# A change to a kernel

A Trainium2 kernel in raw Bass. Each change is traced through the code before it is run; then its result is given, and at the end why.

## The inputs

From the reference program:

~~~python
kernel_name = 'mk_conv_seq_d2_conv_nchw256_44b6dc'
~~~

The reference program's inputs, by name, type and shape:

~~~text
x: float32 [4, 256, 56, 56]
L0_conv_w_theta: float32 [128, 256]
L0_conv_b_theta: float32 [128]
L0_conv_w_phi: float32 [128, 256]
L0_conv_b_phi: float32 [128]
L0_conv_w_g: float32 [128, 256]
L0_conv_b_g: float32 [128]
L0_conv_w_rec: float32 [256, 128]
L0_conv_b_rec: float32 [256]
L0_conv_bn_gamma: float32 [256]
L0_conv_bn_beta: float32 [256]
L0_conv_bn_mean: float32 [256]
L0_conv_bn_var: float32 [256]
L1_conv_in_proj_w1: float32 [1024, 256]
L1_conv_conv_w1: float32 [512, 4]
L1_conv_conv_b1: float32 [512]
L1_conv_x_proj_w1: float32 [48, 512]
L1_conv_dt_proj_w1: float32 [512, 16]
L1_conv_dt_proj_b1: float32 [512]
L1_conv_A_log1: float32 [512, 16]
L1_conv_D1: float32 [512]
L1_conv_out_proj_w1: float32 [256, 512]
L1_conv_in_proj_w2: float32 [1024, 256]
L1_conv_conv_w2: float32 [512, 4]
L1_conv_conv_b2: float32 [512]
L1_conv_x_proj_w2: float32 [48, 512]
L1_conv_dt_proj_w2: float32 [512, 16]
L1_conv_dt_proj_b2: float32 [512]
L1_conv_A_log2: float32 [512, 16]
L1_conv_D2: float32 [512]
L1_conv_out_proj_w2: float32 [256, 512]
L1_conv_cat_conv_w: float32 [256, 512]
L1_conv_cat_conv_b: float32 [256]
~~~

## The kernel

This version passes the check below. Parts that the changes do not touch are left out, as marked.

~~~python
from contextlib import ExitStack
import concourse.bass as bass
from concourse import mybir
BATCH, CH, SIDE = 4, 256, 56
NPOS = SIDE * SIDE
CMID = 128
DIN, NST, DTR, DCONV = 512, 16, 16, 4
SEQ, FEAT = SIDE, CH
TSEQ = 8
T = TSEQ * SEQ
TPB = NPOS // T
TILES = BATCH * TPB
DB = DIN // 128
GP = NST // 2
SLOTS = DB * GP
XPM = 2 * NST + DTR
TCH = T // 4
HALF = 128
W_IN, W_OUT, W_XP = 0, 2 * 2 * DIN, 2 * 2 * DIN + DB * FEAT
W_DT = W_XP + DB * XPM
W_CW = W_DT + DIN
W_CB = W_CW + DB * DCONV
W_D = W_CB + DB
W_A = W_D + DB
W_COLS = W_A + DB * NST
KCOLS = 2 * CH + 4
K_REC, K_BTH, K_CAT, K_CST, K_R = 256, 512, 513, 515, 517
J_COLS, J_BIAS = 768, 512
BN_EPS = 1e-5
DT0, JOB_BANK, CHAIN = 32, 3, 17
RESTART, A_TOP = 1e28, -1e-25
fp32 = mybir.dt.float32
ALU, ACT = mybir.AluOpType, mybir.ActivationFunctionType
EXP_SET = "exp_and_others"
SCHEDULE = {
# ... lines 36 to 41 left out
FRONT = ("x0", "x1", "c0", "c1", "x2", "x3", "c2", "c3", "xp", "dt0", "dt1", "dt2", "dt3")
BACK = ("y3", "out0", "out1")
TURN = ("t0", "t1")
SILU_Z_AT, SILU_X_AT, SOFTPLUS_AT = 9, 16, 25
TAKE_Y_AT = {5: 3, 14: 0, 22: 1, 29: 2}
GATE_AT = {8: 3, 14: 0, 24: 1, 30: 2}
DTX_AT, LATE_DTX_AT, RESTART_AT = 30, 7, (31, 12)
PART_FROM, FIN_FROM = TILES + 1, TILES + TPB + 1
FIN_TILES = range(PART_FROM, 2 * TILES)
def fin_of(t):
    return (BATCH - 1, t - PART_FROM, True) if t < FIN_FROM else ((t - FIN_FROM) // TPB, (t - FIN_FROM) % TPB, False)
HERE = (0,)
PLAN = {
# ... lines 55 to 74 left out
JOBS = {(t, place): job for t, jobs in PLAN.items() for place, job in zip("ab", jobs)}
ORDER = sorted(JOBS)
ITEMS = {"gram": 3, "small": 3, "image": 2}
def has(t, name):
    if name[0] in "ab":
        return (t, name[0]) in JOBS and int(name[1]) < ITEMS[JOBS[t, name[0]][0]]
    if name[0] == "t":
        return t + 2 < TILES
    return name[0] != "f" or t in FIN_TILES
def images_before(q):
    return sum(JOBS[k][0] == "image" for k in ORDER[:q])
def due(engine, n):
    return [name for name, at in SCHEDULE.items() if at[engine] == n]
BX_RING, HC_RING = 5, 6
def by_pool(n):
    return n % SLOTS in (1, 4, 6, 10, 14, 17, 20, 22, 26, 27)
POOL_SLOTS = sum(by_pool(n) for n in range(SLOTS))
DVE_SLOTS = SLOTS - POOL_SLOTS
POOL_LAG, SUMS_LAG = 5, 4
def so_far(pool, n):
    steps, rest = divmod(n + 1, SLOTS)
    return steps * (POOL_SLOTS if pool else DVE_SLOTS) + sum(by_pool(k) == pool for k in range(rest))
def view(t, offset, dims, parts=128, first=0):
    row = t.shape[1]
    return bass.AP(tensor=t, offset=first * row + offset, ap=[[row, parts]] + [list(d) for d in dims])
def prologue(nc, a, x_in, w, w_dram, cat_dram, u_img, k_dram, s1_dram, kw_dram, ident):
    PAIRS, RING = 13, 3
    TAIL = NPOS % (2 * HALF)
    W2 = CH + 2
    with ExitStack() as ctx:
        sb = lambda name, cols, parts=128: ctx.enter_context(nc.sbuf_tensor(name, [parts, cols], fp32))
        sem = lambda name: ctx.enter_context(nc.semaphore(name))
        ps = ctx.enter_context(nc.psum_tensor("pro_ps", [128, 8 * 512], fp32))
        bank = lambda i: ps[:, i * 512:(i + 1) * 512]
        s1w, kw = sb("s1w", J_COLS), sb("kw", K_R)
        wpg, pgbias = s1w[:, 0:512], s1w[:, J_BIAS:J_BIAS + 256]
        wtheta, wrec = kw[:, 0:CH], kw[:, K_REC:K_REC + CH]
# ... lines 112 to 130 left out
        ut_ready, ut_taken, u_stored = sem("ut_ready"), sem("ut_taken"), [sem(f"u_stored{o}") for o in range(RING)]
        def upto(eng, signal, count):
            if count > 0:
                eng.wait_ge(signal, count)
# ... lines 135 to 157 left out
        WITH_PAIR = {(0, i): [n] for i, n in zip(range(4, 12), M0)}
# ... lines 159 to 171 left out
        def raws(m):
            n = str(m + 1)
            xp = a["L1_conv_x_proj_w" + n]
            return [(raw_in[m][:, :].rearrange("p (r c) -> p r c", r=8), a["L1_conv_in_proj_w" + n].rearrange("(r p) c -> p r c", p=128)),
                    (raw_out[m][:, :].rearrange("p (r c) -> p r c", r=2), a["L1_conv_out_proj_w" + n].rearrange("(r p) c -> p r c", p=128)),
                    (raw_xp[m][0:2 * NST, :], xp[DTR:DTR + 2 * NST, :]), (raw_xp[m][2 * NST:XPM, :], xp[0:DTR, :]),
                    (raw_dt[m][:, :].rearrange("p (j c) -> p j c", j=DB), a["L1_conv_dt_proj_w" + n].rearrange("(j p) c -> p j c", p=128)),
                    (raw_a[m][:, :].rearrange("p (j c) -> p j c", j=DB), a["L1_conv_A_log" + n].rearrange("(j p) c -> p j c", p=128))]
        def direct(m):
            n = str(m + 1)
            return [(pack[m][:, W_CW:W_CW + DB * DCONV].rearrange("p (j c) -> p j c", j=DB), a["L1_conv_conv_w" + n].rearrange("(j p) c -> p j c", p=128)),
                    (pack[m][:, W_CB:W_CB + DB], a["L1_conv_conv_b" + n].rearrange("(j p) -> p j", p=128)),
                    (pack[m][:, W_D:W_D + DB], a["L1_conv_D" + n].rearrange("(j p) -> p j", p=128)),
                    (pack[m][DT0 + DTR:DT0 + DTR + 1, W_DT:W_DT + DIN], a["L1_conv_dt_proj_b" + n].unsqueeze(0))]
        pieces = [(b, i) for b in HERE for i in range(TPB)]
        image = lambda ap, i: ap.rearrange("(k p) n -> p k n", p=128)[:, :, i * T:(i + 1) * T]
        with nc.Block() as block, nc.allow_non_contiguous_dma(reason="small per-channel vectors"):
            @block.sync
            def _(sp):
                for dst, src in smalls:
                    sp.dma_start(dst, src).then_inc(small_in, 16)
                for dst, src in vectors:
                    sp.dma_start(dst, src).then_inc(vectors_in, 16)
                for dst, src in raws(0):
                    sp.dma_start(dst, src).then_inc(raw_ready[0], 16)
                sp.wait_ge(cleared, 1)
                for m in range(2):
                    for dst, src in direct(m):
                        sp.dma_start(dst, src).then_inc(pack_in, 16)
                sp.dma_start(raw_cat[:, :].rearrange("p (r c) -> p r c", r=2),
                             a["L1_conv_cat_conv_w"].rearrange("(r p) c -> p r c", p=128)).then_inc(cat_in, 16)
                for dst, src in raws(1):
                    sp.dma_start(dst, src).then_inc(raw_ready[1], 16)
                sp.wait_ge(copied, EARLY[-1] + 1)
                sp.wait_ge(chain, CHAIN)
# ... lines 207 to 222 left out
                def norm_root():
                    act.wait_ge(chain, 1)
                    nc.scalar.activation(root[:, 0:W2], bn[:, W2:2 * W2], ACT.Sqrt).then_inc(bn_root, 1)
                def take_piece(q):
                    b, i = pieces[q]
                    upto(act, u_stored[q % RING], 16 * (q // RING))
                    for oc in range(2):
                        act.wait_ge(ut_ready, 2 * q + oc + 1)
                        nc.scalar.activation(uo[q % RING][:, oc * T:(oc + 1) * T], bank(6 + oc)[:, 0:T], ACT.Identity,
                                             bias=kn[b][:, 2 * CH + 2 + oc:2 * CH + 3 + oc]).then_inc(ut_taken, 1)
# ... lines 233 to 250 left out
            def _(pe):
# ... lines 252 to 268 left out
                def project(b, i):
                    upto(pe, pg_taken, PAIRS * b + i - 1)
                    rows = HALF if i < PAIRS - 1 else TAIL
                    for h in range(2 if i < PAIRS - 1 else 1):
                        n0 = (2 * i + h) * HALF
                        for k in range(2):
                            last = nc.tensor.matmul(bank((b + i) % 2)[0:rows, h * 256:(h + 1) * 256],
                                                    xb[b][:, k * NPOS + n0:k * NPOS + n0 + rows],
                                                    wpg[:, k * 256:(k + 1) * 256], start=(k == 0), stop=(k == 1))
                    last.then_inc(pg_ready, 1)
                def add_pair(b, i):
                    pe.wait_ge(pg_taken, PAIRS * b + i + 1)
                    if i == 0:
                        upto(pe, k_dve, 3 * (b - 1) + 1)
                    rows = HALF if i < PAIRS - 1 else TAIL
                    for h in range(2 if i < PAIRS - 1 else 1):
                        s = pg[(b + i) % 2]
                        last = nc.tensor.matmul(bank(2)[:, 0:CMID], s[0:rows, h * 256 + 128:h * 256 + 256],
                                                s[0:rows, h * 256:h * 256 + 128],
                                                start=(i == 0 and h == 0), stop=(i == PAIRS - 1))
                    last.then_inc(mt_step, 1)
                def make_r(b):
                    pe.wait_ge(k_dve, 3 * b + 1)
                    if b == 0:
                        pe.wait_ge(chain, CHAIN)
                    nc.tensor.matmul(bank(5)[:, 0:CH], mt_sb[:, :], wrec, start=True, stop=True).then_inc(k_pe, 1)
                def make_k(b):
                    pe.wait_ge(k_dve, 3 * b + 2)
                    for k in range(2):
                        nc.tensor.matmul(bank(4)[:, k * CH:(k + 1) * CH], wtheta[:, k * 128:(k + 1) * 128], r_sb[:, :],
                                         start=True, stop=True)
                    for k in range(2):
                        last = nc.tensor.matmul(bank(5)[:, CH + k:CH + k + 1], r_sb[:, k * 128:(k + 1) * 128],
                                                btheta, start=True, stop=True)
                    last.then_inc(k_pe, 1)
# ... lines 304 to 338 left out
            @block.vector
            def _(dve):
                count = [1]
                def link(ins):
                    count[0] += 1
                    ins.then_inc(chain, 1)
                    dve.wait_ge(chain, count[0])
                def normalize():
                    dve.wait_ge(vectors_in, 16 * len(vectors))
                    gamma, var, beta, mean, brec = (bn[:, i * W2:(i + 1) * W2] for i in range(5))
                    r, s = root[:, 0:W2], root[:, W2:2 * W2]
                    nc.vector.tensor_scalar_add(var, var, BN_EPS).then_inc(chain, 1)
                    dve.wait_ge(chain, 1)
                    yield
                    dve.wait_ge(bn_root, 1)
                    yield link(nc.vector.reciprocal(r, r))
                    yield link(nc.vector.tensor_tensor(s, r, r, ALU.mult))
# ... lines 356 to 367 left out
                    link(nc.vector.tensor_copy(cstu, cst[:, CH:CH + 2]))
                    dve.wait_ge(copied, EARLY[-1] + 1)
                    link(nc.vector.tensor_tensor(wrec, wrec, invn[:, 0:CH], ALU.mult))
                    assert count[0] == CHAIN
                steps = normalize()
                def take_turn(n):
                    srcs, rows, cols, dst = jobs[n]
                    dve.wait_ge(turned, n + 1)
                    o = job_bank(n) * 512
                    if n == M0[0]:
                        dve.wait_ge(cleared, 1)
                    nc.vector.tensor_copy(dst, ps[0:rows, o:o + len(srcs) * cols]).then_inc(copied, 1)
                def take_a(m):
                    dve.wait_ge(a_exp, m + 1)
                    nc.vector.tensor_scalar(pack[m][:, W_A:W_A + DB * NST], raw_a[m][:, :], -1.0, A_TOP, ALU.mult, ALU.min).then_inc(a_made, 1)
                def take_pair(b, i):
                    dve.wait_ge(pg_ready, PAIRS * b + i + 1)
                    upto(dve, mt_step, PAIRS * b + i - 1)
                    if i < PAIRS - 1:
                        nc.vector.tensor_tensor(view(pg[(b + i) % 2], 0, [[256, 2], [1, 256]], HALF),
                                                bank((b + i) % 2)[0:HALF, :].rearrange("p (h c) -> p h c", h=2),
                                                view(s1w, J_BIAS, [[0, 2], [1, 256]], HALF), ALU.add).then_inc(pg_taken, 1)
                    else:
                        nc.vector.tensor_tensor(pg[(b + i) % 2][0:TAIL, 0:256], bank((b + i) % 2)[0:TAIL, 0:256],
                                                pgbias[0:TAIL], ALU.add).then_inc(pg_taken, 1)
                def take_r(b):
                    dve.wait_ge(k_pe, 2 * b + 1)
                    nc.vector.tensor_copy(r_sb[:, :], bank(5)[:, 0:CH]).then_inc(k_dve, 1)
                def take_k(b):
                    dve.wait_ge(k_pe, 2 * b + 2)
                    nc.vector.tensor_tensor(kn[b][:, 0:2 * CH], bank(4), id2[:, :], ALU.add)
                    nc.vector.tensor_tensor(kn[b][:, 2 * CH:2 * CH + 2], bank(5)[:, CH:CH + 2], catb, ALU.add)
                    nc.vector.tensor_tensor(kn[b][:, 2 * CH + 2:2 * CH + 4], bank(5)[:, CH:CH + 2], cstu, ALU.add).then_inc(k_dve, 1)
                def first_half(b):
                    for i in range(PAIRS):
# ... lines 403 to 413 left out
                    for _ in steps:
                        pass
                    dve.wait_ge(mt_step, PAIRS * (b + 1))
                    upto(dve, k_pe, 2 * b - 1)
                    nc.vector.tensor_copy(mt_sb[:, :], bank(2)[:, 0:CMID]).then_inc(k_dve, 1)
                for m in range(2):
                    last = nc.vector.memset(pack[m][:, W_DT:W_DT + DIN], 0.0)
                last.then_inc(cleared, 1)
                dve.wait_ge(small_in, 16 * len(smalls))
                for n in EARLY:
                    take_turn(n)
# ... lines 425 to 428 left out
def mambas(nc, w, u_img, u_dram, s1_dram, kw_dram, w_dram, y_dram, bc_dram, x_in, k_dram, cat_dram, part_dram, out, ident):
    with ExitStack() as ctx:
        sb = lambda name, cols, parts=128, dt=fp32: ctx.enter_context(nc.sbuf_tensor(name, [parts, cols], dt))
        sem = lambda name: ctx.enter_context(nc.semaphore(name))
        ps = ctx.enter_context(nc.psum_tensor("mamba_ps", [128, 8 * 512], fp32))
        bank = lambda i: ps[:, i * 512:(i + 1) * 512]
        decay = [ps[:, i * 1024:i * 1024 + 2 * T] for i in range(2)]
# ... lines 436 to 443 left out
        b_all, c_all = sb("b_all", NST * T), sb("c_all", NST * T)
        dbx = [sb(f"dbx{i}", 2 * T) for i in range(BX_RING)]
        hc = [sb(f"hc{i}", 2 * T) for i in range(HC_RING)]
# ... lines 447 to 471 left out
        decay_ready, dbx_ready = sem("decay_ready"), sem("dbx_ready")
        scan_done, hc_ready, pc_ready, sums_done = sem("scan_done"), sem("hc_ready"), sem("pc_ready"), sem("sums_done")
# ... lines 474 to 480 left out
        PRELUDE = [(0, n) for n in TURN + FRONT[:8]] + [(1, n) for n in TURN] + [(0, n) for n in FRONT[8:]]
# ... lines 482 to 491 left out
        class Item:
            def __init__(self, t, name):
                self.c = number[t, name]
                self.slot = self.c % 2
            def ready(self):
                return self.c + 1
            def freed(self):
                return self.c // 2 + 1
            def bank_is_free(self):
                return self.c // 2
        def upto(eng, signal, count):
            if count > 0:
                eng.wait_ge(signal, count)
        first = lambda t: t == 0
        last = lambda t: t == 2 * TILES - 1
        CHANGE = TILES
        halves = lambda t, c: t[:, W_IN:W_IN + 4 * DIN].rearrange("p (k c) -> p k c", k=2)[:, :, c:c + DIN]
        with nc.Block() as block:
            @block.sync
            def _(sp):
                def load_u(t):
                    sp.dma_start(u[t % 2][:, :], u_dram[t % TILES]).then_inc(u_ready[t % 2], 16)
                def load_src(t):
                    b, i, part = fin_of(t)
                    if t == PART_FROM:
                        sp.wait_ge(k_saved, 16 * sum(JOBS[k][0] == "small" for k in ORDER))
                        sp.wait_ge(u_out, 16 * images_before(len(ORDER)))
                    if t > PART_FROM:
# ... lines 520 to 530 left out
                def store_out(t):
                    b, i, part = fin_of(t)
                    for oc in range(2):
                        it = Item(t, f"f{oc}")
                        sp.wait_ge(work_free[it.slot], it.freed())
                    to = part_dram[i] if part else out[b].rearrange("(k p) n -> p k n", p=128)[:, :, i * T:(i + 1) * T]
                    sp.dma_start(to, res[:, :].rearrange("p (k n) -> p k n", k=2)).then_inc(out_stored, 16)
                def spread_bc(t):
# ... lines 539 to 543 left out
                    for g in range(GP):
# ... lines 545 to 549 left out
                        row = flat[(NST + 2 * g) * T:(NST + 2 * g + 2) * T].partition_broadcast(128)
                        sp.dma_start(c_all[:, 2 * g * T:(2 * g + 2) * T], row).then_inc(c_loaded[g], 16)
                def store(t):
                    it = Item(t, "out1")
                    sp.wait_ge(work_free[it.slot], it.freed())
                    sp.dma_start(y_dram[t].rearrange("(c p) f -> p c f", p=TCH),
                                 ytok[:, :].rearrange("p (c f) -> p c f", f=FEAT)).then_inc(y_stored, 16)
                def load_tokens(t):
                    if t > 0:
                        sp.wait_ge(work_ready, Item(t - 1, "t1").ready())
                    if t // TPB not in HERE and t % TPB == 0:
                        sp.wait_ge(u_out, 16 * sum(JOBS[k][0] == "image" and JOBS[k][1] <= t // TPB for k in ORDER))
                    sp.dma_start(utok.rearrange("p (c f) -> p c f", c=4), u_tok[t // TPB, t % TPB]).then_inc(tok_ready, 16)
                def save_u(t):
                    for name in TURN:
                        it = Item(t, name)
                        sp.wait_ge(work_free[it.slot], it.freed())
                    sp.dma_start(u_dram[t], u[t % 2][:, :]).then_inc(u_saved[t % 2], 16)
# ... lines 568 to 606 left out
            def _(pe):
                def take(item):
                    upto(pe, work_free[item.slot], item.bank_is_free())
                    return work[item.slot]
                def in_proj(t, name, c0):
                    b = take(Item(t, name))
                    for k in range(2):
                        ins = nc.tensor.matmul(b[:, 0:T], win(k, c0), u[t % 2][:, k * T:(k + 1) * T], start=(k == 0), stop=(k == 1))
                    ins.then_inc(work_ready, 1)
                def conv(t, j):
                    raw = Item(t, f"x{j}")
                    pe.wait_ge(work_free[raw.slot], raw.freed())
                    if t % TILES == 0:
                        pe.wait_ge(taps_ready, DB * (t // TILES) + j + 1)
                    b = take(Item(t, f"c{j}"))
                    for back in range(DCONV):
                        k = (j * DCONV + DCONV - 1 - back) * 128
                        ins = nc.tensor.matmul(seqs(b[:, 0:T])[:, :, back:SEQ], taps[:, k:k + 128],
                                               seqs(blk(x[t % 2], j))[:, :, 0:SEQ - back], start=(back == 0), stop=(back == DCONV - 1))
                    ins.then_inc(work_ready, 1)
                def x_proj(t):
                    pe.wait_ge(silu_ready, 2 * t + 1)
                    b = take(Item(t, "xp"))
                    for j in range(DB):
                        ins = nc.tensor.matmul(b[0:XPM, 0:T], w[:, W_XP + j * XPM:W_XP + (j + 1) * XPM], blk(x[t % 2], j),
                                               start=(j == 0), stop=(j == DB - 1))
                    ins.then_inc(work_ready, 1)
                def dt_proj(t, j):
                    if j == 0:
                        it = Item(t, "xp")
                        pe.wait_ge(work_free[it.slot], it.freed())
                    b = take(Item(t, f"dt{j}"))
                    nc.tensor.matmul(b[:, 0:T], w[DT0:DT0 + DTR + 1, W_DT + j * 128:W_DT + (j + 1) * 128], rows[DT0:DT0 + DTR + 1, :],
                                     start=True, stop=True).then_inc(work_ready, 1)
                def front_item(t, name):
                    if name == "x0":
# ... lines 643 to 658 left out
                def out_proj(t, i):
                    if i == 0 and t == CHANGE:
                        pe.wait_ge(out_loaded, 16)
                    it = Item(t, f"out{i}")
                    b = take(it)
                    for h in range(2):
                        c = 2 * i + h
                        for j in range(DB):
                            ins = nc.tensor.matmul(b[0:TCH, h * FEAT:(h + 1) * FEAT],
                                                   sz[t % 2][:, j * T + c * TCH:j * T + (c + 1) * TCH],
                                                   w[:, W_OUT + j * FEAT:W_OUT + (j + 1) * FEAT], start=(j == 0), stop=(j == DB - 1))
                    ins.then_inc(work_ready, 1)
                def turn_back(t, j):
                    pe.wait_ge(ytr_ready, DB * t + j + 1)
                    b = take(Item(t, f"y{j}"))
                    for c in range(4):
                        ins = nc.tensor.matmul(b[:, c * TCH:(c + 1) * TCH], ytr[j % 2][:, c * 128:(c + 1) * 128], ident[0:TCH, 0:TCH],
                                               start=(c == 0), stop=(c == 3), is_transpose=True, skip_group_check=True)
                    ins.then_inc(work_ready, 1)
# ... lines 678 to 691 left out
                def turn_tokens(t, k):
                    if k == 0:
                        pe.wait_ge(tok_ready, 16 * (t + 1))
                    b = take(Item(t, f"t{k}"))
                    for c in range(4):
                        ins = nc.tensor.matmul(b[:, c * TCH:(c + 1) * TCH], utok[:, c * FEAT + k * 128:c * FEAT + (k + 1) * 128],
                                               ident[0:TCH, 0:TCH], start=(c == 0), stop=(c == 3), is_transpose=True, skip_group_check=True)
                    ins.then_inc(work_ready, 1)
# ... lines 700 to 757 left out
                def job_item(t, name):
                    kind, b, i = JOBS[t, name[0]]
                    k = int(name[1])
                    if k == 0:
                        pe.wait_ge(job_in, 16 * (ORDER.index((t, name[0])) + 1))
                    if kind == "gram":
                        add_gram(t, name[0], k, i)
                    elif kind == "small":
                        make_small(t, name[0], k)
                    else:
                        make_image(t, name[0], k, b)
                def back_item(t, name):
                    if name == "out0":
                        it = Item(t, "y3")
                        pe.wait_ge(work_free[it.slot], it.freed())
                    if name[0] == "y":
                        turn_back(t, int(name[1]))
                    else:
                        out_proj(t, int(name[3]))
                def sums(n):
                    t, j, g = n // SLOTS, n // GP % DB, n % GP
                    if g == 0:
                        if j == 0 and t % TILES == 0:
                            pe.wait_ge(skip_ready, t // TILES + 1)
                        upto(pe, ytr_ready, DB * t + j - 1)
                        for c in range(4):
                            nc.tensor.matmul(y_ps[j % 2][:, c * 128:(c + 1) * 128], x[t % 2][:, j * T + c * TCH:j * T + (c + 1) * TCH],
                                             skip[:, j * 128:(j + 1) * 128], start=(c == 0), stop=False, skip_group_check=True)
                    if by_pool(n):
                        pe.wait_ge(pc_ready, so_far(True, n))
                    else:
                        pe.wait_ge(hc_ready, so_far(False, n))
                    for e in range(2):
                        for c in range(4):
                            ins = nc.tensor.matmul(y_ps[j % 2][:, c * 128:(c + 1) * 128], hc[n % HC_RING][:, e * T + c * TCH:e * T + (c + 1) * TCH],
                                                   ident[:, :], start=False, stop=(g == GP - 1 and e == 1), is_transpose=True,
                                                   skip_group_check=True)
                    ins.then_inc(sums_done, 1)
                for t in range(2 * TILES):
                    if first(t):
                        for of, name in PRELUDE:
                            if name in TURN:
                                turn_tokens(of, int(name[1]))
                            else:
                                front_item(of, name)
                        pe.wait_ge(s1_in, 16)
                    for n in range(SLOTS):
                        for name in due(0, n):
                            if name in BACK:
                                if not first(t):
                                    back_item(t - 1, name)
                            elif name in TURN:
                                if has(t, name):
                                    turn_tokens(t + 2, int(name[1]))
                            elif name[0] in "ab":
                                if has(t, name):
                                    job_item(t, name)
                            elif name in FRONT:
                                if not last(t):
                                    front_item(t + 1, name)
                            elif name[0] == "z":
                                if name == "z0" and t == CHANGE:
                                    pe.wait_ge(z_loaded, 16)
                                in_proj(t, name, DIN + int(name[1]) * 128)
                            elif name[0] == "f":
                                if t in FIN_TILES:
                                    fin(t, int(name[1]))
                            else:
                                turn_back(t, int(name[1]))
                        if n >= SUMS_LAG or not first(t):
                            sums(SLOTS * t + n - SUMS_LAG)
                    if last(t):
                        for n in range(SLOTS - SUMS_LAG, SLOTS):
                            sums(SLOTS * t + n)
                        for name in BACK:
                            back_item(t, name)
            @block.scalar
            def _(act):
                def take(item):
                    act.wait_ge(work_ready, item.ready())
                    return work[item.slot]
                def decays(n):
                    t, j, g = n // SLOTS, n // GP % DB, n % GP
                    if g == 0 and j % 2 == 0:
                        act.wait_ge(dt_cut, 2 * t + j // 2 + 1)
                    if n >= 2:
                        if by_pool(n - 2):
                            act.wait_ge(scan_done, n - 1)
                        else:
                            act.wait_ge(hc_ready, so_far(False, n - 2))
                    if n == SLOTS * CHANGE:
                        act.wait_ge(a_loaded, 16)
                    for e in range(2):
                        c = j * NST + 2 * g + e
                        scale = w[:, W_A + c:W_A + c + 1] if t < CHANGE else a_next[:, c:c + 1]
                        ins = nc.scalar.activation(decay[g % 2][:, e * T:(e + 1) * T], blk(dt[t % 2], j), ACT.Exp, scale=scale)
                    ins.then_inc(decay_ready, 1)
                def take_front(t, name):
                    it = Item(t, name)
                    j = int(name[-1]) if name != "xp" else 0
                    if name == "xp":
                        b = take(it)
                        nc.scalar.copy(bc_rows, b[0:2 * NST, 0:T]).then_inc(rows_ready, 1)
                        nc.scalar.copy(rows[DT0:DT0 + DTR, :], b[2 * NST:XPM, 0:T]).then_inc(work_free[it.slot], 1)
                    elif name[0] == "x":
                        if j == 0 and t >= 2:
                            act.wait_ge(sums_done, SLOTS * (t - 1) - GP + 1)
                        nc.scalar.copy(blk(x[t % 2], j), take(it)[:, 0:T]).then_inc(work_free[it.slot], 1)
                    elif name[0] == "c":
                        nc.scalar.activation(blk(x[t % 2], j), take(it)[:, 0:T], ACT.Identity,
                                             bias=w[:, W_CB + j:W_CB + j + 1]).then_inc(work_free[it.slot], 1)
                    else:
                        nc.scalar.copy(blk(dt[t % 2], j), take(it)[:, 0:T]).then_inc(work_free[it.slot], 1)
                def take_z(t, j):
                    it = Item(t, f"z{j}")
                    nc.scalar.copy(blk(sz[t % 2], j), take(it)[:, 0:T]).then_inc(work_free[it.slot], 1)
                def cut(t, h):
                    act.wait_ge(dtx_ready, 2 * t + h + 1)
                    nc.scalar.copy(seqs(pair(dt[t % 2], h))[:, :, 0], restart[:, :]).then_inc(dt_cut, 1)
                def load_front():
                    it = Item(CHANGE - 1, "dt3")
                    act.wait_ge(work_free[it.slot], it.freed())
                    act.dma_start(halves(w, 0), halves(w_dram, 0)).then_inc(front_loaded, 16)
                    act.dma_start(w[:, W_XP:W_A], w_dram[:, W_XP:W_A]).then_inc(front_loaded, 16)
                def make_taps(j):
                    if j == 0:
                        act.wait_ge(front_loaded, 32)
                    act.wait_ge(work_ready, Item(CHANGE - 1, f"c{j}").ready())
                    for k in range(j * DCONV, (j + 1) * DCONV):
                        ins = nc.scalar.activation(taps[:, k * 128:(k + 1) * 128], ident[:, :], ACT.Copy, scale=w[:, W_CW + k:W_CW + k + 1])
                    ins.then_inc(taps_ready, 1)
                def make_skip():
                    act.wait_ge(sums_done, SLOTS * (CHANGE - 1) + 3 * GP + 1)
                    for j in range(DB):
                        ins = nc.scalar.activation(skip[:, j * 128:(j + 1) * 128], ident[:, :], ACT.Copy, scale=w[:, W_D + j:W_D + j + 1])
                    ins.then_inc(skip_ready, 1)
                def silu_x(t):
                    it = Item(t, "c3")
                    act.wait_ge(work_free[it.slot], it.freed())
                    nc.scalar.activation(x[t % 2][:, :], x[t % 2][:, :], ACT.Silu).then_inc(silu_ready, 1)
                    nc.scalar.preload_act_table_set(EXP_SET)
                def softplus(t):
                    it = Item(t, "dt3")
                    act.wait_ge(work_free[it.slot], it.freed())
                    nc.scalar.activation(dt[t % 2][:, :], dt[t % 2][:, :], ACT.Softplus).then_inc(softplus_ready, 1)
                    nc.scalar.preload_act_table_set(EXP_SET)
                def silu_z(t):
                    it = Item(t, "z3")
                    act.wait_ge(work_free[it.slot], it.freed())
                    nc.scalar.activation(sz[t % 2][:, :], sz[t % 2][:, :], ACT.Silu).then_inc(silu_ready, 1)
                    nc.scalar.preload_act_table_set(EXP_SET)
                def take_y(t, j):
                    act.wait_ge(sums_done, SLOTS * t + GP * (j + 1))
                    if DB * t + j >= 2:
                        act.wait_ge(work_ready, Item((DB * t + j - 2) // DB, f"y{(j - 2) % DB}").ready())
                    nc.scalar.copy(ytr[j % 2][:, :], y_ps[j % 2]).then_inc(ytr_ready, 1)
                def take_fin(t, oc):
                    if oc == 0:
                        upto(act, out_stored, 16 * (t - PART_FROM))
                    it = Item(t, f"f{oc}")
                    nc.scalar.activation(res[:, oc * T:(oc + 1) * T], take(it)[:, 0:T], ACT.Identity,
                                         bias=now[:, 2 * CH + oc:2 * CH + oc + 1]).then_inc(work_free[it.slot], 1)
                def take_tokens(t, k):
                    if k == 0 and t >= 2:
                        act.wait_ge(u_saved[t % 2], 16 * (t // 2))
                    it = Item(t, f"t{k}")
                    nc.scalar.copy(u[t % 2][:, k * T:(k + 1) * T], take(it)[:, 0:T]).then_inc(work_free[it.slot], 1)
                def load_job(q):
                    if q < len(ORDER):
                        kind, b, i = JOBS[ORDER[q]]
                        if kind == "small":
                            act.dma_start(xs[:, 0:K_R], kw_dram).then_inc(job_in, 16)
                        else:
                            act.dma_start(xs.rearrange("p (k n) -> p k n", k=2),
                                          x_in[b].rearrange("(k p) n -> p k n", p=128)[:, :, i * T:(i + 1) * T]).then_inc(job_in, 16)
# ... lines 933 to 969 left out
                def take_out(t, i):
                    if i == 0:
                        upto(act, y_stored, 16 * t)
                    it = Item(t, f"out{i}")
                    nc.scalar.copy(ytok[:, i * 512:(i + 1) * 512], take(it)[0:TCH, :]).then_inc(work_free[it.slot], 1)
# ... lines 975 to 977 left out
                for t in range(2 * TILES):
# ... lines 979 to 989 left out
                    for n in range(SLOTS):
# ... lines 991 to 1005 left out
                        for name in due(1, n):
# ... lines 1007 to 1015 left out
                            elif name[0] == "z":
                                take_z(t, int(name[1]))
                            elif name[0] == "f":
                                if t in FIN_TILES:
                                    take_fin(t, int(name[1]))
                            elif name in FRONT and not last(t):
                                take_front(t + 1, name)
                        if n == SILU_Z_AT:
                            silu_z(t)
                        if not last(t):
                            if n == SILU_X_AT:
                                silu_x(t + 1)
                            if n == SOFTPLUS_AT:
                                softplus(t + 1)
                                if t + 1 == CHANGE - 1:
                                    load_front()
                    if last(t):
                        take_y(t, DB - 1)
                        for i in range(2):
                            take_out(t, i)
            @block.vector
            def _(dve):
                def gate(t, j):
                    it = Item(t, f"y{j}")
                    dve.wait_ge(work_ready, it.ready())
                    ins = nc.vector.tensor_tensor(blk(sz[t % 2], j), work[it.slot][:, 0:T], blk(sz[t % 2], j), ALU.mult)
                    ins.then_inc(work_free[it.slot], 1)
                def scan(n):
                    g = n % GP
                    h = decay[g % 2]
                    dve.wait_ge(decay_ready, n + 1)
                    dve.wait_ge(dbx_ready, n + 1)
                    if by_pool(n):
                        upto(dve, sums_done, n + 1 - HC_RING)
                    dst = hc[n % HC_RING][:, :] if by_pool(n) else h
                    nc.vector.tensor_tensor_scan(dst, h, dbx[n % BX_RING][:, :], 0.0, ALU.mult, ALU.add).then_inc(scan_done, 1)
                def weigh(n):
                    t, g = n // SLOTS, n % GP
                    dve.wait_ge(c_loaded[g], 16 * t + 16)
                    upto(dve, sums_done, n + 1 - HC_RING)
                    dve.wait_ge(scan_done, n + 1)
                    nc.vector.tensor_tensor(hc[n % HC_RING][:, :], decay[g % 2], c_all[:, 2 * g * T:(2 * g + 2) * T], ALU.mult).then_inc(hc_ready, 1)
                def make_taps(j):
                    for k in range(j * DCONV, (j + 1) * DCONV):
                        ins = nc.vector.tensor_scalar_mul(taps[:, k * 128:(k + 1) * 128], ident[:, :], w[:, W_CW + k:W_CW + k + 1])
                    ins.then_inc(taps_ready, 1)
                def make_skip():
                    for j in range(DB):
                        ins = nc.vector.tensor_scalar_mul(skip[:, j * 128:(j + 1) * 128], ident[:, :], w[:, W_D + j:W_D + j + 1])
                    ins.then_inc(skip_ready, 1)
                nc.vector.memset(ones[:, :], 1.0).then_inc(ones_set, 1)
                nc.vector.memset(rows[DT0:DT0 + 32, :], 1.0).then_inc(ones_set, 1)
                for t in range(2 * TILES):
                    if first(t):
                        for j in range(DB):
                            make_taps(j)
                        make_skip()
                    for n in range(SLOTS):
                        scan(SLOTS * t + n)
                        if n in GATE_AT:
                            j = GATE_AT[n]
                            if j == 0:
                                dve.wait_ge(silu_ready, 2 * t + 2)
                            if j < DB - 1:
                                gate(t, j)
                            elif not first(t):
                                gate(t - 1, j)
                        if not by_pool(n):
                            weigh(SLOTS * t + n)
                    if last(t):
                        gate(t, DB - 1)
            @block.gpsimd
            def _(pool):
                def make_dtx(t, h):
                    pool.wait_ge(softplus_ready, t + 1)
                    upto(pool, dbx_ready, SLOTS * (t - 1) + 16 * (h + 1))
                    nc.gpsimd.tensor_tensor(pair(dtx, h), pair(dt[t % 2], h), pair(x[t % 2], h), ALU.mult).then_inc(dtx_ready, 1)
                def make_dbx(n):
                    t, j, g = n // SLOTS, n // GP % DB, n % GP
                    if g == 0 and j % 2 == 0:
                        pool.wait_ge(dtx_ready, 2 * t + j // 2 + 1)
                    if j == 0:
                        pool.wait_ge(b_loaded[g], 16 * t + 16)
                    upto(pool, scan_done, n + 1 - BX_RING)
                    nc.gpsimd.tensor_tensor(view(dbx[n % BX_RING], 0, [[T, 2], [1, T]]), view(dtx, j * T, [[0, 2], [1, T]]),
                                            view(b_all, 2 * g * T, [[T, 2], [1, T]]), ALU.mult).then_inc(dbx_ready, 1)
                def weigh(n):
                    t, g = n // SLOTS, n % GP
                    pool.wait_ge(c_loaded[g], 16 * t + 16)
                    pool.wait_ge(scan_done, n + 1)
                    nc.gpsimd.tensor_tensor(hc[n % HC_RING][:, :], hc[n % HC_RING][:, :], c_all[:, 2 * g * T:(2 * g + 2) * T], ALU.mult).then_inc(pc_ready, 1)
                nc.gpsimd.memset(restart[:, :], RESTART).then_inc(restart_set, 1)
                for t in range(2 * TILES):
                    if first(t):
                        make_dtx(t, 0)
                    for n in range(SLOTS):
                        make_dbx(SLOTS * t + n)
                        late = SLOTS * t + n - POOL_LAG
                        if by_pool(late) and (n >= POOL_LAG or not first(t)):
                            weigh(late)
                        if n == LATE_DTX_AT:
                            make_dtx(t, 1)
                        if not last(t) and n == DTX_AT:
                            make_dtx(t + 1, 0)
                    if last(t):
                        for n in range(SLOTS - POOL_LAG, SLOTS):
                            if by_pool(n):
                                weigh(SLOTS * t + n)
def finish(nc, x_in, y_dram, k_dram, cat_dram, part_dram, out):
    last, left = BATCH - 1, fin_of(2 * TILES)
    with ExitStack() as ctx:
        sb = lambda name, cols: ctx.enter_context(nc.sbuf_tensor(name, [128, cols], fp32))
        sem = lambda name: ctx.enter_context(nc.semaphore(name))
        ps = ctx.enter_context(nc.psum_tensor("fin_ps", [128, 8 * 512], fp32))
# ... lines 1130 to 1142 left out
        with nc.Block() as block:
            @block.sync
            def _(sp):
                sp.dma_start(cat_t[:, :], cat_dram).then_inc(fixed, 16)
                for i in range(TPB):
                    sp.dma_start(halves(y1[i]), piece(y_img[1][last], i)).then_inc(y1_ready[i], 16)
                for i in range(TPB):
                    sp.wait_ge(taken, i + 1)
                    sp.dma_start(piece(image(out[last]), i), halves(part[i])).then_inc(stored, 16)
                sp.wait_ge(stored, 16 * TPB)
# ... lines 1153 to 1190 left out
            @block.vector
            def _(dve):
                for i in range(TPB):
                    dve.wait_ge(part_ready[i], 16)
                    dve.wait_ge(made, i + 1)
                    for oc in range(2):
                        h = part[i][:, oc * T:(oc + 1) * T]
                        ins = nc.vector.tensor_tensor(h, out_bank(i, oc), h, ALU.add)
                    ins.then_inc(taken, 1)
def build(nc, a, out):
    x_in = a["x"].rearrange("b c h w -> b c (h w)")
    out = out.rearrange("b c h w -> b c (h w)")
    w_dram = nc.dram_tensor("w_scratch", [128, W_COLS], fp32).ap()
    cat_dram = nc.dram_tensor("cat_scratch", [128, 4 * CH], fp32).ap()
    u_img = nc.dram_tensor("u_image", [BATCH, CH, NPOS], fp32).ap()
    u_dram = nc.dram_tensor("u_scratch", [TILES, 128, 2 * T], fp32).ap()
    s1_dram = nc.dram_tensor("s1_scratch", [128, J_COLS], fp32).ap()
    kw_dram = nc.dram_tensor("kw_scratch", [128, K_R], fp32).ap()
    k_dram = nc.dram_tensor("k_scratch", [BATCH, 128, KCOLS], fp32).ap()
    y_dram = nc.dram_tensor("y_scratch", [2 * TILES, T, FEAT], fp32).ap()
    part_dram = nc.dram_tensor("part_scratch", [TPB, 128, 2, T], fp32).ap()
    bc_dram = nc.dram_tensor("bc_scratch", [2, 2 * NST, T], fp32).ap()
    with ExitStack() as ctx:
        ident = ctx.enter_context(nc.sbuf_tensor("ident", [128, 128], fp32))
        w = ctx.enter_context(nc.sbuf_tensor("w", [128, W_COLS], fp32))
# ... lines 1216 to 1218 left out
_INS = ["x"] + ["L0_conv_" + n for n in ("w_theta", "b_theta", "w_phi", "b_phi", "w_g", "b_g", "w_rec", "b_rec", "bn_gamma",
# ... lines 1220 to 1222 left out
def kernel(**inputs):
    import numpy as np
    import concourse.bacc as bacc
    from concourse.bass_utils import run_bass_kernel_spmd
    nc = bacc.Bacc("TRN2", target_bir_lowering=False, num_devices=1)
    arrays = {n: np.ascontiguousarray(inputs[n]) for n in _INS}
    arrays["ident"] = np.eye(128, dtype=np.float32)
    aps = {n: nc.dram_tensor(f"in_{n}", v.shape, mybir.dt.from_np(v.dtype), kind="ExternalInput").ap() for n, v in arrays.items()}
    out = nc.dram_tensor("out_0", (BATCH, CH, SIDE, SIDE), fp32, kind="ExternalOutput").ap()
    build(nc, aps, out)
    r = run_bass_kernel_spmd(nc, [{f"in_{n}": v for n, v in arrays.items()}], core_ids=[0])
    return r.results[0]["out_0"]
~~~

## The check

Each version is built for the chip and then run in the instruction-level simulator with its race detector on. The run must end, and the outputs must be finite and agree with the reference within bounds. A version can fail by a data race, a semaphore race, a deadlock, NaN or inf, wrong values, a read of memory that it has not written, or a refusal by the build. The simulator fills memory that was never written with NaN and refuses most reads of bytes that still belong to an earlier tile.

## Change 1, to the kernel above

~~~diff
--- before.py
+++ after.py
@@ -88,12 +88,16 @@
 BX_RING, HC_RING = 5, 6
 def by_pool(n):
     return n % SLOTS in (1, 4, 6, 10, 14, 17, 20, 22, 26, 27)
-POOL_SLOTS = sum(by_pool(n) for n in range(SLOTS))
-DVE_SLOTS = SLOTS - POOL_SLOTS
 POOL_LAG, SUMS_LAG = 5, 4
+def halved(n):
+    return not by_pool(n) and n % SLOTS not in GATE_AT
+def count_to(n, of):
+    steps, rest = divmod(max(n + 1, 0), SLOTS)
+    return steps * sum(of(k) for k in range(SLOTS)) + sum(of(k) for k in range(rest))
+def scans_to(n):
+    return count_to(n, lambda k: 1 + halved(k))
 def so_far(pool, n):
-    steps, rest = divmod(n + 1, SLOTS)
-    return steps * (POOL_SLOTS if pool else DVE_SLOTS) + sum(by_pool(k) == pool for k in range(rest))
+    return count_to(n, lambda k: (0 if by_pool(k) != pool else 1 + halved(k)))
 def view(t, offset, dims, parts=128, first=0):
     row = t.shape[1]
     return bass.AP(tensor=t, offset=first * row + offset, ap=[[row, parts]] + [list(d) for d in dims])
@@ -783,11 +787,11 @@
                         for c in range(4):
                             nc.tensor.matmul(y_ps[j % 2][:, c * 128:(c + 1) * 128], x[t % 2][:, j * T + c * TCH:j * T + (c + 1) * TCH],
                                              skip[:, j * 128:(j + 1) * 128], start=(c == 0), stop=False, skip_group_check=True)
-                    if by_pool(n):
-                        pe.wait_ge(pc_ready, so_far(True, n))
-                    else:
-                        pe.wait_ge(hc_ready, so_far(False, n))
                     for e in range(2):
+                        if e == 0 and by_pool(n):
+                            pe.wait_ge(pc_ready, so_far(True, n))
+                        elif e == 0 or halved(n):
+                            pe.wait_ge(hc_ready, so_far(False, n) - (halved(n) and e == 0))
                         for c in range(4):
                             ins = nc.tensor.matmul(y_ps[j % 2][:, c * 128:(c + 1) * 128], hc[n % HC_RING][:, e * T + c * TCH:e * T + (c + 1) * TCH],
                                                    ident[:, :], start=False, stop=(g == GP - 1 and e == 1), is_transpose=True,
@@ -842,7 +846,7 @@
                         act.wait_ge(dt_cut, 2 * t + j // 2 + 1)
                     if n >= 2:
                         if by_pool(n - 2):
-                            act.wait_ge(scan_done, n - 1)
+                            act.wait_ge(scan_done, scans_to(n - 2))
                         else:
                             act.wait_ge(hc_ready, so_far(False, n - 2))
                     if n == SLOTS * CHANGE:
@@ -1041,20 +1045,27 @@
                     ins = nc.vector.tensor_tensor(blk(sz[t % 2], j), work[it.slot][:, 0:T], blk(sz[t % 2], j), ALU.mult)
                     ins.then_inc(work_free[it.slot], 1)
                 def scan(n):
-                    g = n % GP
-                    h = decay[g % 2]
+                    g, parts = n % GP, 2 if halved(n) else 1
+                    cols = 2 * T // parts
+                    dve.wait_ge(dbx_ready, n + 1)
                     dve.wait_ge(decay_ready, n + 1)
-                    dve.wait_ge(dbx_ready, n + 1)
                     if by_pool(n):
                         upto(dve, sums_done, n + 1 - HC_RING)
-                    dst = hc[n % HC_RING][:, :] if by_pool(n) else h
-                    nc.vector.tensor_tensor_scan(dst, h, dbx[n % BX_RING][:, :], 0.0, ALU.mult, ALU.add).then_inc(scan_done, 1)
+                    for e in range(parts):
+                        first = e * cols
+                        h = decay[g % 2][:, first:first + cols]
+                        dst = hc[n % HC_RING][:, :] if by_pool(n) else h
+                        nc.vector.tensor_tensor_scan(dst, h, dbx[n % BX_RING][:, first:first + cols], 0.0, ALU.mult, ALU.add).then_inc(scan_done, 1)
                 def weigh(n):
-                    t, g = n // SLOTS, n % GP
+                    t, g, parts = n // SLOTS, n % GP, 2 if halved(n) else 1
+                    cols = 2 * T // parts
                     dve.wait_ge(c_loaded[g], 16 * t + 16)
                     upto(dve, sums_done, n + 1 - HC_RING)
-                    dve.wait_ge(scan_done, n + 1)
-                    nc.vector.tensor_tensor(hc[n % HC_RING][:, :], decay[g % 2], c_all[:, 2 * g * T:(2 * g + 2) * T], ALU.mult).then_inc(hc_ready, 1)
+                    for e in range(parts):
+                        first = e * cols
+                        dve.wait_ge(scan_done, scans_to(n) - (parts - 1 - e))
+                        nc.vector.tensor_tensor(hc[n % HC_RING][:, first:first + cols], decay[g % 2][:, first:first + cols],
+                                                c_all[:, 2 * g * T + first:2 * g * T + first + cols], ALU.mult).then_inc(hc_ready, 1)
                 def make_taps(j):
                     for k in range(j * DCONV, (j + 1) * DCONV):
                         ins = nc.vector.tensor_scalar_mul(taps[:, k * 128:(k + 1) * 128], ident[:, :], w[:, W_CW + k:W_CW + k + 1])
@@ -1096,13 +1107,13 @@
                         pool.wait_ge(dtx_ready, 2 * t + j // 2 + 1)
                     if j == 0:
                         pool.wait_ge(b_loaded[g], 16 * t + 16)
-                    upto(pool, scan_done, n + 1 - BX_RING)
+                    upto(pool, scan_done, scans_to(n - BX_RING))
                     nc.gpsimd.tensor_tensor(view(dbx[n % BX_RING], 0, [[T, 2], [1, T]]), view(dtx, j * T, [[0, 2], [1, T]]),
                                             view(b_all, 2 * g * T, [[T, 2], [1, T]]), ALU.mult).then_inc(dbx_ready, 1)
                 def weigh(n):
                     t, g = n // SLOTS, n % GP
                     pool.wait_ge(c_loaded[g], 16 * t + 16)
-                    pool.wait_ge(scan_done, n + 1)
+                    pool.wait_ge(scan_done, scans_to(n))
                     nc.gpsimd.tensor_tensor(hc[n % HC_RING][:, :], hc[n % HC_RING][:, :], c_all[:, 2 * g * T:(2 * g + 2) * T], ALU.mult).then_inc(pc_ready, 1)
                 nc.gpsimd.memset(restart[:, :], RESTART).then_inc(restart_set, 1)
                 for t in range(2 * TILES):
~~~

### Trace

1. The hunks, in order.
 - Helpers: `POOL_SLOTS` and `DVE_SLOTS` go; `halved`, `count_to` and `scans_to` arrive; `so_far` is rebuilt.
 - PE `sums`: the waits on `pc_ready` and `hc_ready` move inside the `e` loop, one per half where `halved(n)`.
 - ACT `decays`: the `scan_done` target becomes `scans_to(n - 2)`.
 - DVE `scan`: one or two scans over `decay` (PSUM) and `dbx`, with one `scan_done` each; the first two waits swap places.
 - DVE `weigh`: one or two multiplies into `hc`, with one `hc_ready` each.
 - Pool `make_dbx` and `weigh`: their `scan_done` targets change.

2. Constants. `T = 8 * 56 = 448`, so `2 * T = 896`. `SLOTS = 4 * 8 = 32`, and there are `2 * TILES = 56` steps. Pool has 10 slots (1, 4, 6, 10, 14, 17, 20, 22, 26, 27) and DVE has 22. `GATE_AT` holds 8, 14, 24 and 30; 14 belongs to Pool, so three DVE slots (8, 24, 30) stay whole and 19 are halved. Each step gives 32 + 19 = 51 `scan_done`, 22 + 19 = 41 `hc_ready` and 10 `pc_ready`. `GATE_AT` is defined above `halved`, and the removed names have no other printed use.

3. Do the helper counts match the increments? `count_to(n, of)` sums slots 0..n inclusive. `scans_to(0)` = 2, as slot 0 is halved; `scans_to(1)` = 3, slot 1 being Pool's; `scans_to(2)` = 5; `scans_to(31)` = 51; `scans_to(32)` = 53. DVE emits `for e in range(parts)` with `parts` 2 or 1 by the same predicate, taken modulo `SLOTS`, so slot 32 repeats slot 0. `so_far(False, 0)` = 2 and `so_far(False, 2)` = 4 (slots 0 and 2). `so_far(True, 1)` = 1, since `halved` is false on every Pool slot. At the last n = 1791, `scans_to` = 56 * 51 = 2856. All counts agree.

4. Does splitting the scan alter the numbers? The second half starts with initial 0.0 at column 448, where the old scan carried the state of column 447. Column 448 is position 0 of the first sequence of half e = 1. `cut` writes `restart` (1e28) to position 0 of every sequence in `pair(dt[t % 2], h)`, and both e halves of the decay take `blk(dt[t % 2], j)` as input. `take_a` clamps A to at most -1e-25, so the exponent is at most -1000 and the decay is 0. `make_dtx` reads `dt` before the cut, as `cut` waits for `dtx_ready`, so `dbx` stays finite. The old product was 0 times a finite state, the new one 0 times 0.0. The values are equal.

5. Are the operands legal? `decay[g % 2][:, first:first + cols]` slices an AP of 896 columns to 0:448 or 448:896, in fp32. A scan has one PSUM tensor input and one SBUF input; `weigh` likewise has `decay` in PSUM and `c_all` in SBUF. That meets the Trainium skill's PSUM page, which allows VectorE at most one tensor input from PSUM. All operands start at partition 0, so no quadrant mismatch arises. The `c_all` slice for g = 7, e = 1 is 14 * 448 + 448 = 6720 to 7168 = `NST * T`: in bounds. A Pool slot has `parts` 1 and `cols` 896, matching the full `hc` destination.

6. Does the local `first` break `first(t)`? The assignment is inside `scan` and inside `weigh`, neither of which calls `first`. The DVE step loop still sees the outer lambda.

7. Is the same-engine read after write closed in `weigh`? The VectorE page warns that a read after a write on DVE needs a semaphore. At n = 0, half 0 waits `scan_done >= 1` and half 1 waits `>= 2`. `scan_done` is raised only by DVE, whose queue the skill calls strict FIFO; value 1 therefore means the first scan half. The second scan half may still run while the first weigh half starts, but they touch columns 448:896 and 0:448. At n = 8, unhalved, the wait is `scans_to(8)` - 0, the full count. Both halves share PSUM bank 0 of the pair around column 448 to 511, yet both users are VectorE, so this is no two-engine bank collision.

8. Can ACT overwrite `decay` early, or meet DVE in the bank? `decays(n)` waits, for a Pool slot n - 2, for `scans_to(n - 2)`: n = 3 waits for 3, after scan 1, the last reader there. For a DVE slot it waits for `so_far(False, n - 2)`: n = 2 waits for 2, both weigh halves of slot 0, which themselves follow both scans. In the other direction `decay_ready` rises once, on the ACT instruction of e = 1, and both scan halves follow `dve.wait_ge(decay_ready, n + 1)`. ACT's other decay buffer lies in banks 2 and 3 against 0 and 1. The ordering survives.

9. `dbx` ring. `make_dbx(5)` reuses slot 0 and waits `scans_to(0)` = 2, so both halves have been read. `make_dbx(6)` waits `scans_to(1)` = 3. For n = 4, `scans_to(-1)` is 0 and `upto` skips it. At n = 37 it waits `scans_to(32)` = 53, both halves of slot 32.

10. `hc` ring and PE. `weigh(n)` waits `sums_done` of n - 5 before both halves, and `sums_done` still rises once, on the last transpose of e = 1; hence slot n - 6 has been read whole. PE for n = 0 waits `hc_ready` 1 at e = 0 and 2 at e = 1, reading columns 0:448 then 448:896, exactly what each weigh half wrote. For n = 8 it waits once at e = 0 for the full count. For a Pool slot it waits `pc_ready` at e = 0, and `halved` false drops the second wait. DVE alone raises `hc_ready`, so no other increment can meet the partial wait. PE reading half 0 while DVE writes half 1 is SBUF on disjoint bytes.

11. Pool `weigh` waits `scans_to(n)` before reading `hc`: for n = 1 that is 3, after scan 1. The producer's semaphore covers the whole single scan.

12. Could the finer waits hang? The swapped waits in `scan` are both still required and neither blocks another instruction between them. Every target is a count already reached by the same event that met the old target, or by an earlier half; no new edge points forward. PE's lag of 4 and Pool's lag of 5 are untouched.

13. `spread_bc` reloads `c_all` and `b_all`, and its waits are partly left out; any that call `so_far` follow the new counts, and nothing printed shows a stale raw count. Every printed user of `scan_done` was converted.

14. Weighing: no fault was found. The riskiest new access is weigh half 0 reading `decay` while the second scan half is in flight; `dve.wait_ge(scan_done, scans_to(n) - (parts - 1 - e))` closes it, and the zero decay at column 448 keeps the values. The forecast is a pass, with the hidden waits as remaining doubt.

Verdict before the run: it passes the check (chance of passing: 90 in 100).

### Result

The version passed the check. It also gave the right result on a Trainium2 chip.

## Why change 1 passed

A near version failed with a data race:

~~~text
PsumBankConflict: PSUM bank conflict (core 0): DVE READ(mamba_ps) and the earlier Activation WRITE(mamba_ps) both use PSUM bank 0, partitions 0-31, and nothing orders them: the earlier instruction is Activation instruction #45 and engine DVE is only synchronized with Activation instructions through #44.
Prior Instruction I-29332 : ACT Activation out=[dt.float32@mamba_ps_set+448:[[4096, 128], [1, 448]]] in=[dt.float32@dt0_set:[[1792, 128], [1, 448]], 0, dt.float32@w_set+3801:[[3864, 128], [1, 1]], 0] func=ActivationFunctionType.Exp  update:S[decay_ready]++1
[cut]
~~~

From that version to this one:

~~~diff
--- before.py
+++ after.py
@@ -845,15 +845,16 @@
                     if g == 0 and j % 2 == 0:
                         act.wait_ge(dt_cut, 2 * t + j // 2 + 1)
-                    if n >= 2 and by_pool(n - 2):
-                        act.wait_ge(scan_done, scans_to(n - 2))
+                    if n >= 2:
+                        if by_pool(n - 2):
+                            act.wait_ge(scan_done, scans_to(n - 2))
+                        else:
+                            act.wait_ge(hc_ready, so_far(False, n - 2))
                     if n == SLOTS * CHANGE:
                         act.wait_ge(a_loaded, 16)
                     for e in range(2):
-                        if n >= 2 and not by_pool(n - 2) and (e == 0 or halved(n - 2)):
-                            act.wait_ge(hc_ready, so_far(False, n - 2) - (halved(n - 2) and e == 0))
                         c = j * NST + 2 * g + e
                         scale = w[:, W_A + c:W_A + c + 1] if t < CHANGE else a_next[:, c:c + 1]
                         ins = nc.scalar.activation(decay[g % 2][:, e * T:(e + 1) * T], blk(dt[t % 2], j), ACT.Exp, scale=scale)
-                        ins.then_inc(decay_ready, 1)
+                    ins.then_inc(decay_ready, 1)
                 def take_front(t, name):
                     it = Item(t, name)
@@ -1048,9 +1049,9 @@
                     cols = 2 * T // parts
                     dve.wait_ge(dbx_ready, n + 1)
+                    dve.wait_ge(decay_ready, n + 1)
                     if by_pool(n):
                         upto(dve, sums_done, n + 1 - HC_RING)
                     for e in range(parts):
                         first = e * cols
-                        dve.wait_ge(decay_ready, 2 * n + (1 if parts == 2 and e == 0 else 2))
                         h = decay[g % 2][:, first:first + cols]
                         dst = hc[n % HC_RING][:, :] if by_pool(n) else h
~~~

`decay[0]` spans PSUM columns 0 to 895, and a bank holds 512 fp32. Half 0 (0 to 447) lies in bank 0, but half 1 (448 to 895) starts there too: columns 448 to 511. The halves are disjoint in bytes, not in banks. The deciding rule, on the PSUM page and in the message, is that two engines may not use one bank and quadrant at once, even at disjoint columns.

This version keeps the engines apart. `ins.then_inc(decay_ready, 1)` stands after the `e` loop, so it rises on the second exponential, and `dve.wait_ge(decay_ready, n + 1)` precedes both scan halves. In reverse, ACT waits `so_far(False, n - 2)`, both weigh halves, before it rewrites the buffer.

The near version raised `decay_ready` per half and let scan half 0 wait for `2 * n + 1`. I-29332 writes 448 columns from `mamba_ps_set+448`, which is e = 1. DVE is synchronized only through Activation #44, likely e = 0, while #45 writes bank 0. The DVE reader is not named; scan half 0 is likely. That version's per-half `hc_ready` wait would also let ACT write half 0 while DVE reads half 1; its own fault is not run.

The new scan and weigh splits stay on DVE, in order, with `scan_done` counted per half.

The trace in hindsight. The deciding step is 8: one `decay_ready` on the e = 1 instruction, and a full `hc_ready` count before ACT rewrites. Step 7 already noticed that both halves share bank 0 at columns 448 to 511. Recounted: 51 `scan_done`, 41 `hc_ready` and 10 `pc_ready` per step; 2856 scans at n = 1791; `scans_to(32)` = 53. Step 14 ranked weigh half 0 above the ACT and DVE bank sharing that the near version tripped over. Step 13 rested on the left-out `spread_bc`; the pass settles that doubt for the simulator, and the chip run gave the right result.

To carry over. When a PSUM tile is worked on in column halves to let two engines overlap, check whether the split falls on a 512-column fp32 bank edge; if it does not, the engines must still be ordered by bank and quadrant.
